# A change to a kernel

A Trainium2 kernel in Tile for eight cores. Each change is traced through the code before it is run; then its result is given, and at the end why.

## The inputs

From the reference program:

~~~python
kernel_name = 'mk_seq_postln_d1_jaxref_r8_cd8388'
~~~

The reference program's inputs, by name, type and shape, before any split over the cores:

~~~text
L0_attn_hidden_states: bfloat16 [2, 1024, 256]
L0_attn_Wq: bfloat16 [2048, 256]
L0_attn_Wk: bfloat16 [512, 256]
L0_attn_Wv: bfloat16 [512, 256]
L0_attn_Wo: bfloat16 [256, 2048]
L0_ffn_gate_w: bfloat16 [64, 256]
L0_ffn_w_gate_up: bfloat16 [64, 352, 256]
L0_ffn_w_down: bfloat16 [64, 256, 176]
L0_ffn_ws_gate_up: bfloat16 [704, 256]
L0_ffn_ws_down: bfloat16 [256, 352]
~~~

## The kernel

This version passes the check below. Parts that the changes do not touch are left out, as marked.

~~~python
import contextlib
import math
import ml_dtypes
import numpy as np
import concourse.bass as bass
from concourse import mybir
BF = mybir.dt.bfloat16
F32 = mybir.dt.float32
AF = mybir.ActivationFunctionType
ALU = mybir.AluOpType
AX = mybir.AxisListType
GROUPS = [list(range(8))]
EXPERT = ("core_a", "core_b", "hbm")
KVG = ("core_b", "hbm")
def input_shard_spec():
    return {
        "L0_attn_hidden_states": ("core_a", None, None),
        "L0_attn_Wq": (KVG, None),
        "L0_attn_Wk": (KVG, None),
        "L0_attn_Wv": (KVG, None),
        "L0_attn_Wo": (None, KVG),
        "L0_ffn_w_gate_up": (EXPERT, None, None),
        "L0_ffn_w_down": (EXPERT, None, None),
    }
# ... lines 25 to 43 left out
def kernel(tc, ins, outs):
# ... lines 45 to 51 left out
    pc_d = [nc.dram_tensor(f"pc_d{t}", (128, 128), BF) for t in range(2)]
    with tc.sbuf_pool(name="wp", bufs=1) as wp:
        def T(shape, dt, name):
            return wp.tile(shape, dt, name=name)
# ... lines 56 to 139 left out
        def ybuf(name):
            return {(k, i): T([128, 2 // ny_[k] * nm_[k], 256], BF, f"{name}{k[0]}_{k[1][0]}_{i}") for k in jobs for i in range(ny_[k])}
        yr, ysb = ybuf("yr"), ybuf("ysb")
        def yslice(y, job, e2, m0, mw):
            i, e = (e2, 0) if ny_[job] == 2 else (0, e2)
            return y[job, i][:, e * nm_[job] + m0 : e * nm_[job] + m0 + mw, :]
        outb = [T([128, 256], BF, f"outb{t}") for t in range(2)]
        og = [[T([128, 8, 256], BF, "og0")], [T([64, 8, 256], BF, f"og1_{b}") for b in range(2)]]
        S = {(p, t): T([128, 8, 32, 2], BF, f"S{p}_{t}") for p in range(4) for t in range(2)}
# ... lines 149 to 154 left out
        ET = mybir.EngineType
        with contextlib.ExitStack() as stack:
            stack.enter_context(tc.manual_schedule(engines={ET.PE, ET.Activation, ET.DVE, ET.Pool}))
            sem = {}
            def open_exchanges():
                sem["cc"] = cc = stack.enter_context(tc.collective(replica_groups=GROUPS, shared_outs=[t[:] for t in shared], sems=len(shared)))
                sem.update({id(t): s for t, s in zip(shared, cc.sems)})
            def send(dst, src, **pat):
                s, cc = sem[id(dst)], sem["cc"]
                inc = cc.remote_dma_broadcast_einops(dst[:], src if isinstance(src, bass.AP) else src[:], remote_sem=s, **pat)
                cc.wait_inc(s, inc, acquire=[dst[:]])
            def ln_rs(src, small):
                st = small.tile([128, 6], F32, name="st")
                mv = small.tile([128, 2], F32, name="mv")
                rs = small.tile([128, 1], F32, name="rs")
                nc.vector.bn_stats(out=st[:], in_=src)
                nc.vector.bn_aggr(out=mv[:], in_=st[:])
                nc.vector.tensor_scalar_add(rs[:], mv[:, 1:2], 1e-5)
                nc.gpsimd.tensor_tensor(out=rs[:], in0=rs[:], in1=mhalf[:], op=ALU.pow)
                return mv, rs
            def ln_apply(dst, src, mv, rs, eng=None):
                (eng or nc.vector).tensor_scalar(out=dst, in0=src, scalar1=mv[:, 0:1], scalar2=rs[:, 0:1], op0=ALU.subtract, op1=ALU.mult)
            def chain(t, psum, small, stage):
                v = {}
                def c_sum():
                    xp = psum([128, 512], F32)[:, 0:256]
                    for c in range(4):
                        nc.tensor.matmul(xp, lhsT=misc[:, 512 + 128 * c : 640 + 128 * c], rhs=recv[2 * t + c // 2][:, c % 2, :], start=c == 0, stop=c == 3)
                    if stage:
                        xs = small.tile([128, 256], F32, name="xs")
                        nc.vector.tensor_copy(xs[:], xp)
                        xp = xs[:]
                    mv, rs = ln_rs(xp, small)
                    v["mv"], v["rs"], v["xp"] = mv, rs, xp
                def c_norm():
                    ln_apply(x1b[t][:], v["xp"], v["mv"], v["rs"])
                    send(x1g[t], x1b[t], repeat="R p f -> S p R f")
                def c_low():
                    ln_apply(x1f[t][:], v["xp"], v["mv"], v["rs"])
                    nc.gpsimd.tensor_tensor(out=x1lo[t][:], in0=x1f[t][:], in1=x1b[t][:], op=ALU.subtract)
                def c_tr():
                    tp = psum([128, 1024], BF)[:, 0:256]
                    for k in range(2):
                        nc.tensor.transpose(tp[:, k * 128 : k * 128 + 128], x1b[t][:, k * 128 : k * 128 + 128], ident[:])
                    nc.vector.tensor_copy(x1T[t][:].rearrange("p k q -> p (k q)"), tp)
                def c_logit():
# ... lines 201 to 203 left out
                    m8 = small.tile([128, 8], F32, name="m8")
                    rep = small.tile([128, 64], F32, name="rep")
                    mk = masks[t]
                    lg = small.tile([128, 64], F32, name="lg")
# ... lines 208 to 213 left out
                def c_pos():
                    cnt = psum([128, 512], F32)[:, 0:64]
                    nc.tensor.matmul(cnt, lhsT=nupper if t else upper, rhs=v["mk"][:], start=True, stop=True)
                    nc.vector.scalar_tensor_tensor(
                        out=posx[t][:].rearrange("p s e -> p (s e)"), in0=v["mk"][:],
                        scalar=-209.0 if t else -256.0, in1=cnt, op0=ALU.mult, op1=ALU.add,
                    )
                    send(posr[t], posx[t], rearrange="R p S e -> S p R e")
                def c_exp():
                    v["th"] = th = small.tile([128, 64], F32, name="th")
                    nc.scalar.activation(out=th[:], in_=v["lg"][:], func=AF.Tanh, scale=0.5)
                def w_parts():
                    th = v["th"]
                    ex = small.tile([128, 64], F32, name="ex")
                    den = small.tile([128, 64], F32, name="den")
                    ew = small.tile([128, 64], F32, name="ew")
                    zs = small.tile([128, 1], F32, name="zs")
                    sm = small.tile([128, 1], F32, name="sm")
                    dn = small.tile([128, 1], F32, name="dn")
                    def first():
                        nc.gpsimd.tensor_scalar(out=den[:], in0=th[:], scalar1=-1.0, scalar2=1.0, op0=ALU.mult, op1=ALU.add)
                        nc.gpsimd.tensor_scalar(out=ex[:], in0=th[:], scalar1=1.0, scalar2=None, op0=ALU.add)
                        nc.gpsimd.tensor_copy(pc[t][:, 0:64], posx[t][:].rearrange("p s e -> p (s e)"))
                        nc.vector.reciprocal(den[:], den[:])
                    stt = nc.vector.scalar_tensor_tensor
                    return [
                        first,
                        lambda: stt(out=ex[:], in0=ex[:], scalar=1.0, in1=den[:], op0=ALU.mult, op1=ALU.mult, accum_out=zs[:]),
                        lambda: stt(out=ew[:], in0=ex[:], scalar=1.0, in1=v["mk"][:], op0=ALU.mult, op1=ALU.mult, accum_out=sm[:]),
                        lambda: stt(out=dn[:], in0=zs[:], scalar=1e-20, in1=sm[:], op0=ALU.mult, op1=ALU.add),
                        lambda: nc.vector.reciprocal(dn[:], dn[:]),
                        lambda: nc.vector.tensor_scalar_mul(pc[t][:, 64:128], ew[:], dn[:]),
                    ]
                def c_w():
                    for f in w_parts():
                        f()
                def c_wt():
                    tp = psum([128, 1024], BF)[:, 0:128]
                    nc.tensor.transpose(tp, pc[t][:], ident[:])
                    nc.vector.tensor_copy(pcT[t][:], tp)
                    nc.sync.dma_start(out=pc_d[t][:, :], in_=pcT[t][:])
                    for q in range(2):
                        nc.sync.dma_start(
                            out=pb[t][:, q].rearrange("p e k -> p (e k)"),
                            in_=pc_d[t][64 * q : 64 * q + 64, :].rearrange("(r e) k -> r (e k)", e=8).unsqueeze(1).to_broadcast([8, 16, 1024]),
                        )
                return [c_sum, c_norm, c_tr, c_logit, c_pos, c_w, c_wt, c_exp, c_low, w_parts]
            def new_m(sh, dt):
                return ps_m.tile(sh, dt, name="m")
            def shared_up(t, i, psum, small):
                f0 = (0, 128, 224)[i]
                gu = psum([128, 512], F32)
                for q in range(2):
                    for k in range(2):
                        nc.tensor.matmul(gu[:, q * 128 : q * 128 + 128], lhsT=wsguT[:, k, q * 352 + f0 : q * 352 + f0 + 128], rhs=x1T[t][:, k, :], start=k == 0, stop=k == 1)
                sg = small.tile([128, 128], BF, name="sgs", bufs=3)
                nc.scalar.activation(out=sg[:], in_=gu[:, 0:128], func=AF.Silu)
                return lambda: nc.vector.tensor_tensor(out=hsh[:, i, t * 128 : t * 128 + 128], in0=sg[:], in1=gu[:, 128:256], op=ALU.mult)
            def build_s(p, t, dst):
                nc.vector.tensor_tensor(
                    out=dst,
                    in0=posr[t][:, :, 2 * p : 2 * p + 2].unsqueeze(2).to_broadcast([128, 8, 32, 2]),
                    in1=iota2[:, t * 64 : t * 64 + 64].rearrange("p (c e) -> p c e", e=2).unsqueeze(1).to_broadcast([128, 8, 32, 2]),
                    op=ALU.is_equal,
                )
            def shared_down(t, acc, start):
                for i in range(3):
                    nc.tensor.matmul(acc, lhsT=hsh[:, i, t * 128 : t * 128 + 128], rhs=wsdT[:, i, :], start=i == 0 and start, stop=False, skip_group_check=True)
            def residual(t, acc):
                for src in (x1b[t], x1lo[t]):
                    nc.tensor.matmul(acc, lhsT=ident[:], rhs=src[:], start=False, stop=False, skip_group_check=True)
            def finish_stats(acc, small):
                return (acc, *ln_rs(acc, small))
            def finish_send(t, acc, mv, rs):
                ln_apply(outb[t][:], acc, mv, rs)
                n_ = 128 // len(og[t])
                for b, dst in enumerate(og[t]):
                    send(dst, outb[t][b * n_ : b * n_ + n_, :], repeat="R p f -> S p R f")
            def store(t):
                for b in range(2):
                    (nc.scalar if b else nc.sync).dma_start(
                        out=out[b, t * 512 : t * 512 + 512, :].rearrange("(p r) h -> p r h", r=8),
                        in_=og[t][b][:] if t else og[t][0][b * 64 : b * 64 + 64],
                    )
# ... lines 298 to 300 left out
            with tc.psum_pool(name="ps_s", bufs=4) as ps_s, tc.sbuf_pool(name="rp", bufs=2) as rp:
                def cosb(i, j, n):
                    return cs_t[:, i, j * 256 : j * 256 + 256].unsqueeze(1).to_broadcast([128, n, 256])
                def proj_mm(dst, w, c0, j):
                    for k in range(2):
                        nc.tensor.matmul(dst, lhsT=w[:, k, c0 : c0 + 128], rhs=xT[:, k, j * 256 : j * 256 + 256], start=k == 0, stop=k == 1)
                def v_mm(vp, j):
                    for t in range(2):
                        tt = 2 * j + t
                        for k in range(2):
                            nc.tensor.matmul(vp[:, t * 128 : t * 128 + 128], lhsT=xT[:, k, tt * 128 : tt * 128 + 128], rhs=wvT[:, k, :], start=k == 0, stop=k == 1)
                def v_evac(vp, j):
                    nc.scalar.copy(out=vA[:, 2 * j : 2 * j + 2, 0:128], in_=vp.rearrange("p (t d) -> p t d", t=2))
                def rot_weights(dst, src):
                    for half in range(2):
                        a, b = half * 64, 64 - half * 64
                        nc.vector.tensor_copy(
                            dst[:].rearrange("p k (h d) -> p k h d", d=128)[:, :, :, a : a + 64],
                            src[:].rearrange("p k (h d) -> p k h d", d=128)[:, :, :, b : b + 64],
                        )
                def new_p(first):
                    if first:
                        return ps_s.tile([128, 512], F32, name="s")[:].rearrange("p (a b) -> p a b", a=2)
                    return ps_m.tile([128, 2, 256], F32, name="m")
                def pe_rope(dst, w, wr, c0, j, eng, first=False, act=False):
                    m = new_p(first)
                    proj_mm(m[:, 0, :], w, c0, j)
                    proj_mm(m[:, 1, :], wr, c0, j)
                    t12 = rp.tile([128, 2, 256], BF, name="t12")
                    if act:
                        both = rp.tile([128, 2, 256], BF, name="both")
                        nc.scalar.copy(out=both[:], in_=m[:])
                        m = both
                    nc.vector.tensor_tensor(out=t12[:], in0=m[:], in1=cs_t[:, :, j * 256 : j * 256 + 256], op=ALU.mult)
                    eng.tensor_tensor(out=dst, in0=t12[:, 0], in1=t12[:, 1], op=ALU.add)
                def pe_rope_k(j, **kw):
                    pe_rope(kT[:, j * 256 : j * 256 + 256], wkT, wkR, 0, j, nc.vector, **kw)
                def pe_rope_q(j, h, **kw):
                    pe_rope(qT[:, h, j * 256 : j * 256 + 256], wqT, wqR, h * 128, j, nc.vector, **kw)
                def v_block(j, first=False):
                    vp = new_p(first)[:, 0]
                    v_mm(vp, j)
                    v_evac(vp, j)
                def proj_chunks(j):
                    raw = rp.tile([128, 5, 256], BF, name="raw", bufs=3)
                    sw = rp.tile([128, 5, 256], BF, name="sw", bufs=3)
                    def c_kv(first=False):
                        m = new_p(first)
                        proj_mm(m[:, 0], wkT, 0, j)
                        v_mm(m[:, 1], j)
                        nc.scalar.copy(out=raw[:, 0, :], in_=m[:, 0])
                        v_evac(m[:, 1], j)
                    def c_q(hh, first=False, eng=None):
                        m = new_p(first)
                        for i in range(2):
                            proj_mm(m[:, i, :], wqT, (2 * hh + i) * 128, j)
                        (nc.vector.tensor_copy if eng else nc.scalar.copy)(out=raw[:, 1 + 2 * hh : 3 + 2 * hh, :], in_=m[:])
                        if hh == 1:
                            nc.gpsimd.dma_start(out=sw[0:64], in_=raw[64:128])
                            nc.gpsimd.dma_start(out=sw[64:128], in_=raw[0:64])
                    tok = slice(j * 256, j * 256 + 256)
                    ts_ = {}
                    def c_cos():
                        ts_[1] = t1 = rp.tile([128, 5, 256], BF, name="t1", bufs=1)
                        nc.vector.tensor_tensor(out=t1[:], in0=raw[:], in1=cosb(0, j, 5), op=ALU.mult)
                    def c_sin():
                        ts_[2] = t2 = rp.tile([128, 5, 256], BF, name="t2", bufs=1)
                        nc.vector.tensor_tensor(out=t2[:], in0=sw[:], in1=cosb(1, j, 5), op=ALU.mult)
                    def c_add():
                        t1, t2 = ts_[1], ts_[2]
                        nc.vector.tensor_tensor(out=kT[:, tok], in0=t1[:, 0], in1=t2[:, 0], op=ALU.add)
                        nc.vector.tensor_tensor(out=qT[:, 0:2, tok], in0=t1[:, 1:3], in1=t2[:, 1:3], op=ALU.add)
                        nc.gpsimd.tensor_tensor(out=qT[:, 2:4, tok], in0=t1[:, 3:5], in1=t2[:, 3:5], op=ALU.add)
                    return [c_kv, lambda **kw: c_q(0, **kw), lambda **kw: c_q(1, **kw), c_cos, c_sin, c_add]
                def zero_tail():
                    nc.gpsimd.memset(wsdT[0:32, 2, :], 0.0)
                def wgu_copy(k):
                    nc.vector.tensor_copy(
                        wguC[:, k].rearrange("p e (g f) -> p e g f", g=2),
                        wguT[:, k].rearrange("p (e g f) -> p e g f", e=8, g=2)[:, :, :, 112:176],
                    )
                units = [(j, h) for j in range(4) for h in range(4)]
                pTs, ons, oTs = {}, {}, {}
                def stage_s(u):
                    j, h = units[u]
                    ncol = (2 * j + 1) * 256 + 128
                    pT = ap.tile([128, 1920], BF, name="pT", bufs=4)
                    pTs[u] = pT
                    for c0 in range(0, ncol, 512):
                        cw = min(512, ncol - c0)
                        sp = ps_s.tile([128, 512], F32, name="s")
# ... lines 392 to 402 left out
                def stage_pv(u):
                    j, h = units[u]
                    pT = pTs.pop(u)
                    op = ps_o.tile([128, 2, 132], F32, name="o")
# ... lines 407 to 413 left out
                    on = ap.tile([128, 2, 128], BF, name="on", bufs=3)
                    nc.vector.tensor_tensor(out=on[:], in0=op[:, :, 0:128], in1=rl.unsqueeze(2).to_broadcast([128, 2, 128]), op=ALU.mult)
                    ons[u] = on
                def stage_t(u):
                    j, h = units[u]
                    on = ons.pop(u)
                    if h == 0:
                        oTs[j] = ap.tile([128, 4, 256], BF, name="oT")
                    tp = ps_m.tile([128, 2, 128], BF, name="m")
                    for t in range(2):
                        nc.tensor.transpose(tp[:, t, :], on[:, t, :], ident[:])
                    nc.vector.tensor_copy(oTs[j][:, h, :], tp[:].rearrange("p t q -> p (t q)"))
                def stage_wo(j):
                    oT = oTs.pop(j)
                    wop = ps_m.tile([128, 2, 256], F32, name="m")
                    for h in range(4):
                        for t in range(2):
                            nc.tensor.matmul(wop[:, t, :], lhsT=oT[:, h, t * 128 : t * 128 + 128], rhs=woT[:, h, :], start=h == 0 and t == 0, stop=h == 3, skip_group_check=True)
                    nc.vector.scalar_tensor_tensor(out=part[j][:], in0=xtok[:, 2 * j : 2 * j + 2, :], scalar=0.25, in1=wop[:], op0=ALU.mult, op1=ALU.add)
                    if j:
                        send_part(j)
                def stage_wo_last():
                    j = 3
                    oT = oTs.pop(j)
                    wop = ps_o.tile([128, 2, 256], F32, name="o")
                    for t in range(2):
                        nc.tensor.matmul(wop[:, t, :], lhsT=qident[:], rhs=xtok[:, 2 * j + t, :], start=t == 0, stop=False, skip_group_check=True)
                    for h in range(4):
                        for t in range(2):
                            nc.tensor.matmul(wop[:, t, :], lhsT=oT[:, h, t * 128 : t * 128 + 128], rhs=woT[:, h, :], start=False, stop=h == 3, skip_group_check=True)
                    nc.vector.tensor_copy(part[j][:, 0, :], wop[:, 0, :])
                    nc.scalar.copy(out=part[j][:, 1, :], in_=wop[:, 1, :])
                    send_part(j)
                def send_part(j):
                    send(recv[j], part[j], rearrange="R (a S) b c -> S (R a) b c")
                warm = ps_o.tile([128, 512], F32, name="o")
# ... lines 450 to 452 left out
                for k in range(2):
                    xp0 = ps_m.tile([128, 256], BF, name="m")
# ... lines 455 to 458 left out
                pe_rope_k(0, first=True)
                pe_rope_q(0, 0, first=True, act=True)
                pe_rope_q(0, 1, first=True)
                v_block(0, first=True)
# ... lines 463 to 465 left out
                extra = {
                    0: [lambda: ch1[1](), lambda: ch1[2](eng=True)],
                    1: [lambda: pe_rope_q(0, 2, act=True), lambda: pe_rope_q(0, 3, act=True), ch2[0]],
                    2: [ch2[1], ch1[3]],
                    3: [ch2[2], ch1[4], ch1[5], ch3[0], ch3[1]],
# ... lines 471 to 493 left out
                tc.psum_pool(name="ps_a", bufs=1) as ps_a,
                tc.sbuf_pool(name="ep", bufs=2) as ep,
            ):
                acc = ps_a.tile([128, 2, 256], F32, name="acc")
                def row_check():
                    ge = ep.tile([128, 32], F32, name="ge")
                    rv = rall[:].rearrange("p j h t -> p (j h t)")
                    oks = ep.tile([128, 1], F32, name="oks")
                    nc.vector.tensor_single_scalar(ge[:], rv, 1e-30, ALU.is_ge)
                    nc.vector.scalar_tensor_tensor(out=ge[:], in0=rv, scalar=1e30, in1=ge[:], op0=ALU.is_le, op1=ALU.mult, accum_out=oks[:])
                    nc.vector.tensor_copy(okb[:, 0:1], oks[:])
                def slot_check():
                    cp = new_m([128, 512], F32)
                    nc.tensor.matmul(cp[:, 0:64], lhsT=ones[:], rhs=masks[0][:], start=True, stop=False, skip_group_check=True)
                    nc.tensor.matmul(cp[:, 64:128], lhsT=ones[:], rhs=masks[1][:], start=False, stop=False, skip_group_check=True)
                    for t in range(2):
                        nc.tensor.matmul(cp[:, 128:192], lhsT=ones[:], rhs=masks[t][:], start=False, stop=False, skip_group_check=True)
                    nc.tensor.matmul(cp[:, 192:193], lhsT=ones[:], rhs=okb[:, 0:1], start=False, stop=True, skip_group_check=True)
                    mx = ep.tile([128, 2], F32, name="mx")
                    good = ep.tile([128, 3], F32, name="good")
                    nc.vector.tensor_reduce(out=mx[:, 0:1], in_=cp[:, 0:128], op=ALU.max, axis=AX.X)
                    nc.vector.tensor_reduce(out=mx[:, 1:2], in_=cp[:, 128:192].rearrange("p (s e) -> p s e", e=8)[:, :, 4:8], op=ALU.max, axis=AX.XY)
                    nc.vector.tensor_single_scalar(good[:, 0:1], cp[:, 192:193], 4096.0, ALU.is_equal)
                    nc.vector.scalar_tensor_tensor(out=good[:, 1:2], in0=mx[:, 0:1], scalar=32.5, in1=good[:, 0:1], op0=ALU.is_le, op1=ALU.mult)
                    nc.vector.scalar_tensor_tensor(out=good[:, 2:3], in0=mx[:, 1:2], scalar=48.5, in1=good[:, 1:2], op0=ALU.is_le, op1=ALU.mult)
                    nc.vector.tensor_copy(okb[:], good[:, 2:3].to_broadcast([128, 16]))
                    send(okr, okb, repeat="R p f -> S p R f")
                def read_check():
                    mn = ep.tile([128, 1], F32, name="mn")
                    nc.vector.tensor_reduce(out=mn[:], in_=okr[:], op=ALU.min, axis=AX.XY)
                    nc.vector.tensor_scalar(out=bad_i[:], in0=mn[:], scalar1=-1.0, scalar2=1.0, op0=ALU.mult, op1=ALU.add)
                def keep_clock(n_):
                    for _ in range(n_):
                        nc.tensor.matmul(acc[:].rearrange("p t f -> p (t f)"), lhsT=zeros[:, 0:128], rhs=zeros[:], start=True, stop=True)
                def disp_part(job, xe, r0, nr, k, evac, psum):
                    p, ts = job
                    cs = 16 * nm_[job]
                    dpb = psum([128, 512], F32)
                    dp = dpb[:, 0 : nr * cs * 2].rearrange("p (r c e) -> p r c e", r=nr, e=2)
                    for r in range(nr):
                        for i, t in enumerate(ts):
                            nc.tensor.matmul(
                                dp[:, r, 16 * i : 16 * i + 32].rearrange("p c e -> p (c e)"),
                                lhsT=x1g[t][:, r0 + r, k * 128 : k * 128 + 128], rhs=S[p, t][:, r0 + r].rearrange("p c e -> p (c e)"),
                                start=i == 0, stop=i == len(ts) - 1, skip_group_check=True,
                            )
                    src = dp.rearrange("p r c e -> p e r c")
                    dst = xe[:, k, :, r0 : r0 + nr, :]
                    if evac == "a":
                        nc.scalar.copy(out=dst, in_=src)
                    else:
                        nc.vector.tensor_copy(dst, src)
                def gate_parts(job, e2, xe, gA, gC, uA):
                    n_ = 128 * nm_[job]
                    e = 2 * job[0] + e2
                    rhs = [xe[:, k, e2].rearrange("p r c -> p (r c)") for k in range(2)]
                    def part(dst, lhs):
                        def f():
                            for k in range(2):
                                nc.tensor.matmul(dst, lhsT=lhs(k), rhs=rhs[k], start=k == 0, stop=k == 1)
                        return f
                    return [
                        part(gA[0:112, 0:n_], lambda k: wguT[:, k, e * 352 : e * 352 + 112]),
                        part(gC[:, 0:n_], lambda k: wguC[:, k, e, :]),
                        part(uA[0:112, 0:n_], lambda k: wguT[:, k, e * 352 + 176 : e * 352 + 288]),
                    ]
                def gate_act(k, job, g):
                    gA, gC, uA = g
                    mt = nm_[job]
                    n_ = 128 * mt
                    sA = ep.tile([128, 384], BF, name="sA", bufs=3)
                    sC = ep.tile([128, 384], BF, name="sC", bufs=3)
                    nc.scalar.activation(out=sA[0:112, 0:n_], in_=gA[0:112, 0:n_], func=AF.Silu)
                    nc.scalar.activation(out=sC[64:128, 0:n_], in_=gC[0:64, 0:n_], func=AF.Silu)
                    hA = ep.tile([128, 384], BF, name="hA", bufs=4)
                    muls = []
                    for h_, s_, u_, p0, p1 in ((hC[k % 4], sC, gC, 64, 128), (hA, sA, uA, 0, 112)):
                        muls.append(lambda h_=h_, s_=s_, u_=u_, p0=p0, p1=p1: nc.vector.tensor_tensor(
                            out=h_[p0:p1, 0:n_].rearrange("p (m r a) -> p r m a", m=mt, r=8),
                            in0=s_[p0:p1, 0:n_].rearrange("p (r m a) -> p r m a", m=mt, r=8),
                            in1=u_[p0:p1, 0:n_].rearrange("p (r m a) -> p r m a", m=mt, r=8),
                            op=ALU.mult,
                        ))
                    return hA, muls
                def down(k, job, e2, hA, m0, mw, eng):
                    e = 2 * job[0] + e2
                    yp = ps_o.tile([128, 2, 256], F32, name="o")
                    for i in range(mw):
                        ms = slice((m0 + i) * 128, (m0 + i) * 128 + 128)
                        nc.tensor.matmul(yp[:, i], lhsT=hA[0:112, ms], rhs=wdA[0:112, 0, e * 256 : e * 256 + 256], start=True, stop=False)
                        nc.tensor.matmul(yp[:, i], lhsT=hC[k % 4][:, ms], rhs=wdB[:, 0, e * 256 : e * 256 + 256], start=False, stop=True)
                    eng(out=yslice(ysb, job, e2, m0, mw), in_=yp[:, 0:mw])
                def weights(t, q):
                    es = slice(4 * q, 4 * q + 4)
                    for mm in range(2):
                        eq = ep.tile([128, 4, 128], BF, name="eq", bufs=4)
                        nc.vector.tensor_scalar(out=eq[:], in0=pb[t][:, 0, es, :], scalar1=ctab[:, t + mm : t + mm + 1], scalar2=None, op0=ALU.is_equal)
                        (nc.gpsimd).tensor_tensor(out=swT[t][:, mm, es, :], in0=eq[:], in1=pb[t][:, 1, es, :], op=ALU.mult)
                def combine(job, t, fin=False, es=(0, 1)):
                    p, ts = job
                    for e2 in es:
                        for mm in range(2):
                            m = mm + (t if len(ts) == 2 else 0)
                            nc.tensor.matmul(accs[t], lhsT=swT[t][:, mm, 2 * p + e2, :], rhs=yslice(yr, job, e2, m, 1), start=False, stop=fin and e2 == 1 and mm == 1, skip_group_check=True)
                ch = chain(1, new_m, ep, False)
                accs = {0: acc[:, 0, :]}
                xes = {}
                def new_o(sh, dt):
                    return ps_o.tile(sh, dt, name="o")
                def disp(i, q, evac="a", psum=new_m):
                    job = jobs[i]
                    cs = 16 * nm_[job]
                    if i not in xes:
                        xes[i] = ep.tile([128, 2, 2, 8, cs], BF, name=f"xe{cs}")
                    if len(job[1]) == 1:
                        disp_part(job, xes[i], 0, 8, q, evac, psum)
                    else:
                        disp_part(job, xes[i], q // 2 * 4, 4, q % 2, evac, psum)
                def bs(i):
                    p, ts = jobs[i]
                    for t in ts:
                        build_s(p, t, S[p, t][:])
                steps = [(i, e2) for i in range(len(jobs)) for e2 in range(2)]
                gs, hs = {}, {}
                def new_gu(sh, dt):
                    return ps_g.tile(sh, dt, name="gu")
                def open_mm(k):
                    i, e2 = steps[k]
                    gs[k] = [new_gu([128, 512], F32)[:] for _ in range(3)]
                    return gate_parts(jobs[i], e2, xes[i], *gs[k])
                def mm_pair(k, own=False):
                    i = steps[k][0]
                    a, b, c = (new_gu([128, 512], F32) for _ in range(3))
                    d = new_m([128, 512], F32)[:, 0:256] if own else b[:, 256:512]
                    gs[k] = [a[:, 0:256], a[:, 256:512], b[:, 0:256]]
                    gs[k + 1] = [c[:, 0:256], c[:, 256:512], d]
                    return [gate_parts(jobs[i], e2, xes[i], *gs[k + e2]) for e2 in range(2)]
                def act_silu(k):
                    hs[k], muls = gate_act(k, jobs[steps[k][0]], gs.pop(k))
                    return muls
                def act(k):
                    for f in act_silu(k):
                        f()
                def dn(k, part=None, split=False):
                    i, e2 = steps[k]
                    job = jobs[i]
                    mt = nm_[job]
                    cuts = [(0, 1), (1, 1)] if split else [(m0, min(2, mt - m0)) for m0 in range(0, mt, 2)]
                    for c, (m0, mw) in enumerate(cuts):
                        if part is None or part == c:
                            down(k, job, e2, hs[k], m0, mw, nc.vector.tensor_copy if split and c else nc.scalar.copy)
                    if part in (None, len(cuts) - 1) and (e2 or ny_[job] == 2):
                        b = e2 % ny_[job]
                        send(yr[job, b], ysb[job, b], rearrange="R (S a) b c -> S (R a) b c")
                def comb(i, t, fin=False, es=(0, 1)):
                    combine(jobs[i], t, fin, es)
                def up(t, i):
                    return shared_up(t, i, new_gu, ep)
                def run(*fs):
                    for f in fs:
                        f()
                stage_pv(14), stage_t(13)
                bs(0)
                u0 = [up(0, 0)]
                stage_pv(15)
                u0.append(up(0, 1))
                stage_t(14)
                u0.append(up(0, 2))
                disp(0, 0), disp(0, 1, "a", new_o)
                bs(1)
                stage_t(15)
                run(*u0)
                wA = chA[9]()
                wA[0]()
                stage_wo_last()
                wA[1]()
                p0, p1 = mm_pair(0)
                run(*p0, *p1)
                m0, m1 = act_silu(0), act_silu(1)
                run(m0[0], wA[2], m0[1], wA[3], m1[0], wA[4], m1[1], wA[5])
                disp(1, 0), disp(1, 1)
                chA[6]()
                ch[0]()
                p0, p1 = mm_pair(2)
                run(*p0)
                m2 = act_silu(2)
                m2[0]()
                ch[1]()
                m2[1]()
                run(*p1)
                m3 = act_silu(3)
                dn(0)
                ch[2]()
                run(*m3)
                dn(1)
                ch[3]()
                dn(2), dn(3)
                ch[4]()
                build_s(2, 0, S[2, 0][:])
                ch[8](), ch[7]()
                shared_down(0, accs[0], True), residual(0, accs[0])
                u1 = [up(1, i) for i in range(3)]
                build_s(2, 1, S[2, 1][:])
                disp(2, 0), disp(2, 1, "v"), disp(2, 2, "a", new_o), disp(2, 3, "v", new_o)
                run(*u1)
                build_s(3, 0, S[3, 0][:]), build_s(3, 1, S[3, 1][:])
                run(*open_mm(4)), act(4)
                ch[5]()
                weights(0, 0)
                a, b, c = open_mm(5)
                run(a), disp(3, 0), disp(3, 1, "v"), run(b, c), act(5)
                ch[6]()
                bs(4)
                a, b, c = open_mm(6)
                disp(3, 2), disp(3, 3, "v"), dn(4, 0)
                run(a), dn(4, 1), run(b, c), act(6)
                comb(0, 0)
                bs(5)
                weights(0, 1)
                comb(1, 0)
                row_check()
                slot_check()
                a, b, c = open_mm(7)
                run(a), dn(5, 0), run(b), dn(5, 1), run(c), act(7)
                disp(4, 0), disp(4, 1, "v")
                dn(6)
                p0, p1 = mm_pair(8)
                run(*p0)
                disp(5, 0), disp(5, 1, "v")
                run(*p1)
                dn(7)
                weights(1, 0)
                act(8), act(9)
                comb(2, 0)
                read_check()
                weights(1, 1)
                accs[1] = new_m([128, 512], F32)[:, 0:256]
                dn(8), dn(9)
                p0, p1 = mm_pair(10, True)
                run(*p0), act(10)
                comb(3, 0, True)
                done0 = finish_stats(accs[0], ep)
                run(*p1), act(11)
                dn(10)
                finish_send(0, *done0)
                shared_down(1, accs[1], True), residual(1, accs[1])
                dn(11, None, True)
                bad = nc.values_load(bad_i[0:1, 0:1], min_val=0, max_val=1)
                comb(2, 1), comb(3, 1), comb(4, 1), comb(5, 1, False, (0,))
                comb(5, 1, True, (1,))
                finish_send(1, *finish_stats(accs[1], ep))
        for t in range(2):
            store(t)
        with tc.If(bad > 0), contextlib.ExitStack() as stack:
            yp_ = [swT[t][:].rearrange("p a e k -> p (a e k)").rearrange("p (r f) -> p r f", r=8) for t in range(2)]
            yr_ = [pb[t][:].rearrange("p a e k -> p (a e k)").rearrange("p (r f) -> p r f", r=8) for t in range(2)]
            ps = stack.enter_context(tc.psum_pool(name="ps_f", bufs=2))
            ps1 = stack.enter_context(tc.psum_pool(name="ps_f1", bufs=1))
            fp = stack.enter_context(tc.sbuf_pool(name="fp", bufs=2))
            shared = [*recv, *x1g, *posr, *pb, *og[0], *og[1]]
            cc = stack.enter_context(tc.collective(replica_groups=GROUPS, shared_outs=[t[:] for t in shared], sems=len(shared)))
            sem.clear()
            sem["cc"] = cc
            sem.update({id(t): c for t, c in zip(shared, cc.sems)})
            def psn(sh, dt):
                return ps.tile(sh, dt, name="a")
            for i in range(8):
                oT = fp.tile([128, 4, 128], BF, name="foT")
                nk = (i + 1) * 128
                for h in range(4):
                    sf = fp.tile([128, 1024], F32, name="fs")
                    for c0 in range(0, nk, 512):
                        cw = min(512, nk - c0)
                        sp = psn([128, 512], F32)
                        nc.tensor.matmul(sp[:, 0:cw], lhsT=qT[:, h, i * 128 : i * 128 + 128], rhs=kT[:, c0 : c0 + cw], start=True, stop=True)
                        nc.vector.tensor_copy(sf[:, c0 : c0 + cw], sp[:, 0:cw])
                    nc.gpsimd.affine_select(
                        out=sf[:, nk - 128 : nk], in_=sf[:, nk - 128 : nk], pattern=[[-1, 128]],
                        compare_op=ALU.is_ge, fill=-3.0e38, base=0, channel_multiplier=1,
                    )
                    nm = fp.tile([128, 1], F32, name="fnm")
                    l = fp.tile([128, 1], F32, name="fl")
                    pr = fp.tile([128, 1024], BF, name="fpr")
                    nc.vector.tensor_reduce(out=nm[:], in_=sf[:, 0:nk], op=ALU.max, axis=AX.X)
                    nc.vector.tensor_scalar(out=sf[:, 0:nk], in0=sf[:, 0:nk], scalar1=nm[:, 0:1], scalar2=None, op0=ALU.subtract)
                    nc.scalar.activation(out=pr[:, 0:nk], in_=sf[:, 0:nk], func=AF.Exp, scale=scale, accum_out=l[:])
                    nc.vector.reciprocal(l[:], l[:])
                    pT = fp.tile([128, 8, 128], BF, name="fpT")
                    for k0 in range(0, i + 1, 4):
                        kn = min(4, i + 1 - k0)
                        tp = psn([128, 1024], BF)
                        for k in range(kn):
                            nc.tensor.transpose(tp[:, k * 128 : k * 128 + 128], pr[:, (k0 + k) * 128 : (k0 + k) * 128 + 128], ident[:])
                        nc.vector.tensor_copy(pT[:, k0 : k0 + kn].rearrange("p k q -> p (k q)"), tp[:, 0 : kn * 128])
                    op = psn([128, 512], F32)
                    for k in range(i + 1):
                        nc.tensor.matmul(op[:, 0:128], lhsT=pT[:, k, :], rhs=vA[:, k, 0:128], start=k == 0, stop=k == i)
                    on = fp.tile([128, 128], BF, name="fon")
                    nc.vector.tensor_scalar_mul(on[:], op[:, 0:128], l[:])
                    tp = psn([128, 1024], BF)
                    nc.tensor.transpose(tp[:, 0:128], on[:], ident[:])
                    nc.vector.tensor_copy(oT[:, h, :], tp[:, 0:128])
                wop = psn([128, 512], F32)
                for h in range(4):
                    nc.tensor.matmul(wop[:, 0:256], lhsT=oT[:, h, :], rhs=woT[:, h, :], start=h == 0, stop=h == 3)
                nc.vector.scalar_tensor_tensor(out=part[i // 2][:, i % 2, :], in0=xtok[:, i, :], scalar=0.25, in1=wop[:, 0:256], op0=ALU.mult, op1=ALU.add)
            for j in range(4):
                send(recv[j], part[j], rearrange="R (a S) b c -> S (R a) b c")
            acc = ps1.tile([128, 2, 256], F32, name="facc")
            for t in range(2):
                c_sum, c_norm, c_tr, c_logit, _, c_w, _, c_exp, c_low, _ = chain(t, psn, fp, True)
                c_sum(), c_norm(), c_low(), c_tr(), c_logit(), c_exp(), c_w()
                nc.vector.tensor_copy(posx[t][:].rearrange("p s e -> p (s e)"), pc[t][:, 64:128])
                send(posr[t], posx[t], rearrange="R p S e -> S p R e")
                for i in range(3):
                    shared_up(t, i, psn, fp)()
                shared_down(t, acc[:, t, :], t == 0), residual(t, acc[:, t, :])
            for t in range(2):
                for r0 in (0, 4):
                    xc = fp.tile([128, 2, 512], BF, name="fxc")
                    for k in range(2):
                        tp = psn([128, 1024], BF)
                        for r in range(4):
                            nc.tensor.transpose(tp[:, r * 128 : r * 128 + 128], x1g[t][:, r0 + r, k * 128 : k * 128 + 128], ident[:])
                        nc.vector.tensor_copy(xc[:, k, :], tp[:, 0:512])
                    ya = fp.tile([128, 4, 256], F32, name="fya")
                    for e in range(8):
                        gs_ = [ps1.tile([128, 512], F32, name=f"fg{q}") for q in range(3)]
                        cols = ((112, wguT, e * 352), (128, wguC, None), (112, wguT, e * 352 + 176))
                        for g, (w, src, c0) in zip(gs_, cols):
                            for k in range(2):
                                lhsT = wguC[:, k, e, :] if c0 is None else src[:, k, c0 : c0 + w]
                                nc.tensor.matmul(g[0:w, :], lhsT=lhsT, rhs=xc[:, k, :], start=k == 0, stop=k == 1)
                        sA = fp.tile([128, 512], BF, name="fsA")
                        sC = fp.tile([128, 512], BF, name="fsC")
                        hA = fp.tile([128, 512], BF, name="fhA")
                        hc = fp.tile([128, 512], BF, name="fhC")
                        nc.scalar.activation(out=sA[0:112, :], in_=gs_[0][0:112, :], func=AF.Silu)
                        nc.scalar.activation(out=sC[64:128, :], in_=gs_[1][0:64, :], func=AF.Silu)
                        nc.vector.tensor_tensor(out=hA[0:112, :], in0=sA[0:112, :], in1=gs_[2][0:112, :], op=ALU.mult)
                        nc.vector.memset(hc[0:64, :], 0.0)
                        nc.vector.tensor_tensor(out=hc[64:128, :], in0=sC[64:128, :], in1=gs_[1][64:128, :], op=ALU.mult)
                        for r in range(4):
                            yt = psn([128, 512], F32)
                            rs_ = slice(r * 128, r * 128 + 128)
                            nc.tensor.matmul(yt[:, 0:256], lhsT=hA[0:112, rs_], rhs=wdA[0:112, 0, e * 256 : e * 256 + 256], start=True, stop=False)
                            nc.tensor.matmul(yt[:, 0:256], lhsT=hc[:, rs_], rhs=wdB[:, 0, e * 256 : e * 256 + 256], start=False, stop=True)
                            wt = fp.tile([128, 1], F32, name="fwt")
                            nc.vector.tensor_copy(wt[:], posr[t][:, r0 + r, e : e + 1])
                            if e == 0:
                                nc.vector.tensor_scalar_mul(ya[:, r, :], yt[:, 0:256], wt[:])
                            else:
                                nc.vector.scalar_tensor_tensor(out=ya[:, r, :], in0=yt[:, 0:256], scalar=wt[:], in1=ya[:, r, :], op0=ALU.mult, op1=ALU.add)
                    nc.vector.tensor_copy(yp_[t][:, r0 : r0 + 4, :], ya[:])
                inc = cc.remote_dma_broadcast_einops(yr_[t], yp_[t], remote_sem=sem[id(pb[t])], rearrange="R p S f -> S p R f")
                cc.wait_inc(sem[id(pb[t])], inc, acquire=[pb[t][:]])
            for t in range(2):
                for r in range(8):
                    nc.tensor.matmul(acc[:, t, :], lhsT=ident[:], rhs=yr_[t][:, r, :], start=False, stop=r == 7, skip_group_check=True)
                finish_send(t, *finish_stats(acc[:, t, :], fp))
            for t in range(2):
                store(t)
~~~

## The check

Each version is built for the chip and then run in the instruction-level simulator with its race detector on. The run must end, and the outputs must be finite and agree with the reference within bounds. A version can fail by a data race, a semaphore race, a deadlock, NaN or inf, wrong values, a read of memory that it has not written, or a refusal by the build. The simulator fills memory that was never written with NaN and refuses most reads of bytes that still belong to an earlier tile. Tile gives a tile its slot at its first write; tiles of one tag take their slots in the order in which the code first writes them, while other ready work may be reordered; a deadlock over slots is found when the kernel is built.

## Change 1, to the kernel above

~~~diff
--- before.py
+++ after.py
@@ -691,37 +691,44 @@
                 ch[4]()
                 build_s(2, 0, S[2, 0][:])
                 ch[8](), ch[7]()
+                build_s(3, 0, S[3, 0][:])
                 shared_down(0, accs[0], True), residual(0, accs[0])
-                u1 = [up(1, i) for i in range(3)]
+                run(*[up(1, i) for i in range(3)])
                 build_s(2, 1, S[2, 1][:])
                 disp(2, 0), disp(2, 1, "v"), disp(2, 2, "a", new_o), disp(2, 3, "v", new_o)
-                run(*u1)
-                build_s(3, 0, S[3, 0][:]), build_s(3, 1, S[3, 1][:])
-                run(*open_mm(4)), act(4)
-                ch[5]()
+                run(*open_mm(4))
+                m4 = act_silu(4)
+                w1 = ch[9]()
+                w1[0]()
+                build_s(3, 1, S[3, 1][:])
+                disp(3, 0), disp(3, 1)
+                m4[0](), w1[1](), m4[1]()
+                run(*open_mm(5))
+                m5 = act_silu(5)
+                run(w1[2], m5[0], w1[3], m5[1], w1[4], w1[5])
+                disp(3, 2), disp(3, 3)
+                dn(4)
+                run(*open_mm(6))
                 weights(0, 0)
-                a, b, c = open_mm(5)
-                run(a), disp(3, 0), disp(3, 1, "v"), run(b, c), act(5)
+                act(6)
+                dn(5)
                 ch[6]()
                 bs(4)
-                a, b, c = open_mm(6)
-                disp(3, 2), disp(3, 3, "v"), dn(4, 0)
-                run(a), dn(4, 1), run(b, c), act(6)
-                comb(0, 0)
+                run(*open_mm(7))
+                row_check()
+                act(7)
+                disp(4, 0), disp(4, 1)
+                dn(6)
                 bs(5)
                 weights(0, 1)
-                comb(1, 0)
-                row_check()
                 slot_check()
-                a, b, c = open_mm(7)
-                run(a), dn(5, 0), run(b), dn(5, 1), run(c), act(7)
-                disp(4, 0), disp(4, 1, "v")
-                dn(6)
+                comb(0, 0)
                 p0, p1 = mm_pair(8)
                 run(*p0)
-                disp(5, 0), disp(5, 1, "v")
+                disp(5, 0), disp(5, 1)
                 run(*p1)
                 dn(7)
+                comb(1, 0)
                 weights(1, 0)
                 act(8), act(9)
                 comb(2, 0)
~~~

### Trace

1. The diff, hunk by hunk.
   - `build_s(3, 0, ...)` moves up before `shared_down(0, ...)`: DVE, reads `posr[0]`, writes `S[3,0]`.
   - `u1` plus the later `run(*u1)` become one immediate `run(...)`: tags `gu` and `sgs`, buffer `hsh`.
   - `act(4)` splits into `act_silu(4)` and `m4`. `ch[5]()` becomes `w1 = ch[9]()`, whose six parts are interleaved with `m4` and `m5`.
   - `build_s(3, 1, ...)` moves after `w1[0]()`. `disp(3, 0..3)` move, and all evacuate on ScalarE.
   - `dn(4)` and `dn(5)` are whole instead of in parts. `open_mm(5..7)` run whole.
   - `weights(0,0)`, `ch[6]`, `bs(4)`, `row_check`, `slot_check`, `comb(0,0)`, `comb(1,0)`, `dn(6)` and `bs(5)` are reordered. `disp(4,1)` and `disp(5,1)` go from "v" to "a".

2. `manual_schedule(engines={PE, Activation, DVE, Pool})` leaves the code order as the order on each engine. A cycle therefore needs an instruction that waits on one placed later on some queue. The lines of `ps_m`, `ps_o` and `ps_g` that give their `bufs` are left out, as are `jobs`, `nm_` and `ny_`. The printed steps (12 of them, `mm` indices, `bs(i)`) show that job 2 uses `S[2,0]` and `S[2,1]`, job 3 uses `S[3,0]` and `S[3,1]`, and jobs 4 and 5 are for t=1.

3. First hunk part: does `build_s(3, 0)` have its input? It reads `posr[0]` and `iota2`, as `build_s(2, 0, S[2, 0][:])` does two lines above. `S` has one tile per `(p, t)`, so nothing is overwritten. `shared_down(0, ...)` reads `hsh[:, i, 0:128]`, written by `run(*u0)` earlier.

4. The `gu` tag. `run(*[up(1, i) for i in range(3)])` builds three `gu` tiles (PE), three Silus (ScalarE) and then three DVE products. The list is complete before `run` calls any product, so three `gu` and three `sgs` are live at once, as with `u1` before; `sgs` has `bufs=3`. The products now come before `build_s(2, 1)`, so they release earlier. `open_mm(4)` takes three `gu` tiles whose predecessors' readers all stand earlier. `x1T[1]` was written by `ch[2]()`. No cycle.

5. `open_mm(5)` needs the `gu` tiles of step 4. Their readers are the two Silus in `act_silu(4)` and the products `m4[0]`, `m4[1]`. `m4[0](), w1[1](), m4[1]()` stands before `run(*open_mm(5))`. Could DVE be stuck before `m4[0]`? Ahead of it stand the `reciprocal(den)` in `w1[0]`, which waits for two Pool operations, and `build_s(3, 1)`, which waits for `posr[1]`. The Pool operations need `th` from `ch[7]()`, issued before. `posr[1]` is sent by `ch[4]()`, earlier on every core, and `build_s(2, 1)` already needs it. Neither depends on `open_mm(5)`. Closed.

6. Same test for later steps. `open_mm(6)` needs `m5[0]`, `m5[1]`: they are in `run(w1[2], m5[0], w1[3], m5[1], ...)`, before. `open_mm(7)` needs `act(6)`: before. `mm_pair(8)` needs `act(7)`: before. Each step takes three tiles and is fully consumed before the next three are written.

7. The split of `c_w`. `w_parts` needs `v["th"]`, set by `c_exp` = `ch[7]`; index 9 of the returned list is `w_parts`. `v["mk"]` is set in the left-out part of `c_logit`; `c_pos` already reads it in `ch[4]`. The six parts run in order 0,1,2,3,4,5, each once. `zs` comes from part 1, `sm` from part 2, `dn` from parts 3 and 4, and `pc[1][:, 64:128]` from part 5; `pc[1][:, 0:64]` comes from part 0. `ch[6]()` transposes `pc[1]` after `dn(5)`, so both halves are written. `ch[5]` is removed, and `c_w` was only a loop over the same parts. Parts 4 and 5 remain back to back on DVE with a [P,1] scalar; the Trainium skill, on VectorE, says that such a read needs a semaphore. The dependence is on the tile `dn`, named by both instructions, so the framework sees it.

8. `disp(3, q)`: are all of `S[3, t]` ready? `disp(3,0)` and `disp(3,1)` cover r 0..3, k 0 and 1, with `S[3,0]` (before `shared_down`) and `S[3,1]` (just above). `disp(3,2)` and `disp(3,3)` cover r 4..7. All four stand before `run(*open_mm(6))`, the first reader of `xes[3]`. With `xe48` at `bufs=2`, jobs 2 and 3 use one slot each. `open_mm(5)` reads `xes[2]`, complete after `disp(2,3)`.

9. Evacuation "a" for "v": `nc.scalar.copy(out=dst, in_=src)` reads PSUM fp32 and writes SBUF bf16 with the same patterns as the "a" calls already made for q=0. ScalarE may read PSUM at any dtype. Does the ScalarE queue close a loop? The order is silu4, disp(3,0), disp(3,1), silu5, disp(3,2), disp(3,3), dn4 copies, silu6. PE order is mm4, disp(3,0..1), mm5, disp(3,2..3), dn4, mm6, dn5. The two agree; every `m` tile is evacuated in the order in which it is filled, whatever the `bufs`.

10. `hA` has `bufs=4` and `hC[k % 4]` is reused every four steps. Step 4 overwrites step 0's data: `dn(0)` is far earlier. Step 5 needs `dn(1)`, step 6 `dn(2)`, step 7 `dn(3)`: all earlier. Step 8 needs `dn(4)`, which now stands after `disp(3,3)`; step 9 needs `dn(5)`, after `act(6)`; both precede `act(8), act(9)`. Steps 10 and 11 need `dn(6)` and `dn(7)`, also before. `sA` and `sC` (`bufs=3`): step 7 reuses step 4's slot, whose products are done.

11. Whole `dn(4)` and `dn(5)`: for mt=3 the cuts are (0,2) and (2,1). With `part=None` both run, then in `dn(5)` (e2 = 1) the `send` under `part in (None, len(cuts) - 1)` runs once. Formerly `dn(5,0)` and `dn(5,1)` sent once, at c=1. The count of increments per semaphore is unchanged, and each destination has its own semaphore in `sem`.

12. Does the changed send order matter? The `okr` send moves from before `dn(5)`'s to after it. All cores run the same order, and each wait names its own semaphore. `read_check()` still follows `slot_check()`. If sends sit on the Pool queue, the `dn(5)` send waits for ScalarE copies, PE `dn(4)` and `dn(5)`, `m4` and `m5`; none waits for a later Pool multiply. The `dn(7)` send likewise waits only on work that needs no later Pool instruction.

13. Combines. `comb(0,0)` and `comb(1,0)` read `swT[0][:, mm, 0..3]`, written by `weights(0, 0)`, which is earlier. `comb(2,0)` reads 4..5, from `weights(0, 1)`, earlier. `yr` of jobs 0 to 2 is sent at `dn(1)`, `dn(3)` and `dn(5)` at the latest, before these combines. All are `start=False` into `accs[0]`, opened by `shared_down(0, accs[0], True)`; no other `start=True` hits that bank in between, since `keep_clock` is not called here. `comb(3, 0, True)` stays last.

14. `eq` has `bufs=4`: `weights(0,0)` takes two, `weights(0,1)` two, `weights(1,0)` reuses the first two, whose Pool multiplies were issued earlier. `pb[0]` comes from `chA[6]()`, well before.

15. `row_check` now runs between `open_mm(7)` and `act(7)`. It is DVE work in SBUF and writes `okb[:, 0:1]`. `slot_check` reads that later and then overwrites `okb` after its matmul. `bs(4)` precedes `disp(4,0)`, and `bs(5)` precedes `disp(5,0)`. `disp(4)` precedes `run(*p0)`, and `disp(5)` precedes `mm_pair(10, True)`. `xes[4]` reuses `xes[0]`, last read in `mm_pair(0)`. `cp` of `slot_check` takes one `m` slot and is read by DVE at once.

16. New names `w1`, `m4`, `m5` shadow nothing needed later. The removed `a, b, c` have no later reader. No new tag, shape or dtype appears, so space does not grow.

17. Weighing: no fault found. The riskiest new access is `open_mm(5)` reusing step 4's `gu` banks while `m4` is delayed behind `w1[0]` and `build_s(3, 1)`; `m4[0](), w1[1](), m4[1]()` before it closes that. What remains uncertain is the left-out pool sizes. The forecast is that the version passes.

Verdict before the run: it passes the check (chance of passing: 90 in 100).

### Result

The version passed the check.

## Why change 1 passed

A near version deadlocked:

~~~text
concourse.bass_interp.DeadlockException: Deadlock detected!
Tile gu_1289 (needed by I-1292, InstMatmult from kernel.py::553) is waiting for a slot of tag 'gu' (without tag= or offset=, a tile's tag is its name) of pool 'ps_g' (bufs=3); all of that tag's slots are held by gu_1226, gu_1233, gu_1240.
If the tiles on a line above must be live at the same time, raise bufs= for their tag or give some of them another tag.
Core 0, ins I-1293, InstMatmult from kernel.py::553 deadlocked waiting for instruction I-1292, InstMatmult from kernel.py::553 to start in instruction I-1293
[cut]
~~~

From that version to this one:

~~~diff
--- before.py
+++ after.py
@@ -694,5 +694,5 @@
                 build_s(3, 0, S[3, 0][:])
                 shared_down(0, accs[0], True), residual(0, accs[0])
-                u1 = [up(1, i) for i in range(3)]
+                run(*[up(1, i) for i in range(3)])
                 build_s(2, 1, S[2, 1][:])
                 disp(2, 0), disp(2, 1, "v"), disp(2, 2, "a", new_o), disp(2, 3, "v", new_o)
@@ -706,5 +706,5 @@
                 run(*open_mm(5))
                 m5 = act_silu(5)
-                run(w1[2], u1[0], w1[3], m5[0], w1[4], u1[1], w1[5], m5[1], u1[2])
+                run(w1[2], m5[0], w1[3], m5[1], w1[4], w1[5])
                 disp(3, 2), disp(3, 3)
                 dn(4)
~~~

The easiest place to break is the handover of tag `gu` from the shared up-projection to `open_mm(4)`. The message gives pool `ps_g` `bufs=3`. `[up(1, i) for i in range(3)]` takes all three slots, and each stays held until its returned DVE product has read `gu[:, 128:256]`. Here `run(*[up(1, i) for i in range(3)])` issues those products before `build_s(2, 1, S[2, 1][:])`, so no reader that frees a slot stands behind work that needs `run(*open_mm(4))`.

The near version kept `u1` and ran its products only in `run(w1[2], u1[0], ...)`, after `open_mm(4)`, the `m4` products and `open_mm(5)`. The first matmul of `open_mm(4)` then waited for `u1[0]`, while on DVE `u1[0]` stood behind `m4[0]`, which reads the second tile of `open_mm(4)`, filled by matmuls queued behind that one on PE.

The message's ids fit. Holders `gu_1226`, `gu_1233`, `gu_1240` lie 7 apart: one tile, four matmuls, `sg` and the Silu of one `up`. `gu_1289` is needed by I-1292, which fits three tiles allocated together by `open_mm`, then its first matmul.

Rule, from the message and the code: with three slots, the last reader of each older `gu` tile must be issued ahead of anything on its own engine that depends on the `gu` tile that takes its slot. Later triples keep it: `m4[0](), w1[1](), m4[1]()` precedes `open_mm(5)`, and `m5[0]`, `m5[1]` precede `open_mm(6)`.

On a chip. No chip run of this version is shown, and a pass in the simulator leaves that open.

The trace in hindsight. The forecast was right. Step 4 decided it: it placed the three products before `open_mm(4)`. Step 17 ranked `open_mm(5)` as riskiest; the near version stopped one triple earlier, at `open_mm(4)`: after `gu_1240` come 6 ids of the same `up`, 1 of `build_s(2, 1, ...)` and 41 of the `xe` tile and four `disp(2, q)` calls (a tile, eight matmuls and a copy each), and the next id is 1289.

Step 6 is false in "Each step takes three tiles": `mm_pair(8)` makes three `gu` tiles for steps 8 and 9 together. Step 5 is false in "waits for two Pool operations": `reciprocal(den)` reads only `den`, which one Pool operation writes; the conclusion stands.

Left-out lines: step 8's `xe48`, step 11's mt=3, the job-to-expert map in step 13 and the reuse of `xes[0]` in step 15 rest on unprinted `jobs` and `nm_`. Step 12's Pool queue for sends is a guess. The `ps_g` size, open in steps 2 and 17, is settled as 3 by the message; the pass shows the unprinted pool sizes suffice.

To carry over. When, under `manual_schedule`, deferred closures hold the last read of tiles from a tag with few slots, count the tag's slots and check that those closures are issued ahead of anything on the same engine that writes or depends on the tiles that take those slots.
